# A change to a kernel

A Trainium2 kernel in raw Bass. Each change is traced through the code before it is run; then its result is given, and at the end why.

## The inputs

From the reference program:

~~~python
kernel_name = 'mk_flamingo_gated_d4_seqx_r8_39d388'
~~~

The reference program's inputs, by name, type and shape:

~~~text
x: float32 [32, 64, 128]
ctx_768: float32 [32, 64, 96]
g_xattn: float32 [4]
g_ffn: float32 [4]
L0_xattn_Wq: float32 [128, 128]
L0_xattn_bq: float32 [128]
L0_xattn_Wk: float32 [96, 128]
L0_xattn_bk: float32 [128]
L0_xattn_Wv: float32 [96, 128]
L0_xattn_bv: float32 [128]
L0_ffn_w_gate: float32 [512, 128]
L0_ffn_w_up: float32 [512, 128]
L0_ffn_w_down: float32 [128, 512]
L1_xattn_ln1_g: float32 [128]
L1_xattn_ln1_b: float32 [128]
L1_xattn_ln2_g: float32 [96]
L1_xattn_ln2_b: float32 [96]
L1_xattn_Wq: float32 [128, 128]
L1_xattn_bq: float32 [128]
L1_xattn_Wk: float32 [96, 128]
L1_xattn_bk: float32 [128]
L1_xattn_Wv: float32 [96, 128]
L1_xattn_bv: float32 [128]
L1_xattn_Wo: float32 [128, 128]
L1_xattn_bo: float32 [128]
L1_ffn_gate_w: float32 [16, 128]
L1_ffn_w1: float32 [16, 128, 128]
L1_ffn_w2: float32 [16, 128, 128]
L1_ffn_shared_gu: float32 [256, 128]
L1_ffn_shared_down: float32 [128, 128]
L2_xattn_Wq: float32 [128, 128]
L2_xattn_Wk: float32 [96, 128]
L2_xattn_Wv: float32 [96, 128]
L2_xattn_Wo: float32 [128, 128]
L2_xattn_bo: float32 [128]
L2_ffn_w_gate: float32 [128, 8]
L2_ffn_w1: float32 [8, 128, 256]
L2_ffn_w3: float32 [8, 128, 256]
L2_ffn_w2: float32 [8, 256, 128]
L3_xattn_w_q: float32 [128, 128]
L3_xattn_b_q: float32 [128]
L3_xattn_w_k: float32 [96, 128]
L3_xattn_b_k: float32 [128]
L3_xattn_w_v: float32 [96, 128]
L3_xattn_b_v: float32 [128]
L3_xattn_w_o: float32 [128, 128]
L3_xattn_b_o: float32 [128]
L3_ffn_Wg: float32 [8, 128]
L3_ffn_W1: float32 [8, 352, 128]
L3_ffn_W2: float32 [8, 352, 128]
L3_ffn_W3: float32 [8, 128, 352]
~~~

## The kernel

This version passes the check below. Parts that the changes do not touch are left out, as marked.

~~~python
from contextlib import ExitStack
import numpy as np
import concourse.bass as bass
from concourse import mybir
F32 = mybir.dt.float32
BF16 = mybir.dt.bfloat16
U32 = mybir.dt.uint32
I32 = mybir.dt.int32
ALU = mybir.AluOpType
ACT = mybir.ActivationFunctionType
AX = mybir.AxisListType
P = 128
SEQS, LEN, DIM = 32, 64, 128
CTX = 96
TILES = SEQS * LEN // P
GROUPS = TILES // 4
EPS = 1e-5
HEADS, HEAD = 16, 8
INNER = 512
ROUND = 1.5 * 2.0 ** 23
FAR = -1.0e30
ATT_DEPTH = 8
QFF_DEPTH = 6
C_IDENT, C_HEAD, C_VALUE, C_SEQ, C_IOTA, C_END = 0, 128, 132, 260, 388, 404
# ... lines 25 to 33 left out
class Tile:
    def __init__(self, pair, r, least_pair):
        self.t = pair * 2 + r
        self.par = r % 2
        self.half = pair + r // 2
        self.least = least_pair * 2 + r
def tile_steps(eng, body, depth):
    def steps(pair, least, ends):
        for r in range(2):
            def at(d, r=r):
                tile = Tile(pair, r - d, least)
                if ends and not 0 <= tile.t < TILES:
                    return None
                return tile
            body(at)
    first = (depth + 3) // 2
    for pair in range(first):
        steps(pair, pair, True)
    with eng.Fori(first, TILES // 2) as pair:
        steps(pair, first, False)
    for pair in range(TILES // 2, (TILES + depth + 1) // 2):
        steps(pair, pair, True)
def build(nc, a, out, stop_after=8):
    with ExitStack() as ctx:
        def sb(name, shape, dt=F32):
            return ctx.enter_context(nc.sbuf_tensor(name, shape, dt))
        def sem(name):
            return ctx.enter_context(nc.semaphore(name))
# ... lines 62 to 75 left out
        key_bias4 = sb("key_bias4", [P, 4, 4])
        ctx_nat = sb("ctx_nat", [P, 2, P])
        ctx_norm = sb("ctx_norm", [P, 2, P])
        ctx_all = sb("ctx_all", [P, TILES, CTX])
        xn_all = sb("xn_all", [P, TILES, P])
        stats = sb("stats", [P, 2, TILES, 6])
# ... lines 82 to 101 left out
        on = sb("on", [P, 2, P])
# ... lines 103 to 126 left out
        v1 = xT
        gate_nat = sb("gate_nat", [16, 2, P])
        gate_w = sb("gate_w", [P, 3, 16])
        logit = sb("logit", [P, TILES, 16])
        cent = sb("cent", [P, TILES, 16])
        ex = sb("ex", [P, TILES, 16])
        rmax = sb("rmax", [P, TILES])
        rz = sb("rz", [P, TILES])
        rzi = sb("rzi", [P, TILES])
        best = sb("best", [P, TILES, 8])
        besti = sb("besti", [P, TILES, 8], U32)
        bestf = sb("bestf", [P, TILES, 8])
        wk = sb("wk", [P, TILES, 4])
        hit = sb("hit", [P, TILES, 16])
        hitw = sb("hitw", [P, TILES, 16])
        ew = sb("ew", [P, TILES, 17])
        w_nat = sb("w_nat", [P, 2, 3, 384])
        w_up = sb("w_up", [P, 2, 2, 384])
        w_dn = sb("w_dn", [P, 2, 3, P])
        sg = sb("sg", [P, 2, 512])
        h = sb("h", [P, 2, 3, 512])
        ps = ctx.enter_context(nc.psum_tensor("ps", [P, 8, 512], F32))
        p_score = ps[:, 0:4, 0:256]
        p_oT = ps[:, 4, 0:P]
        p_o = ps[:, 5, 0:288].rearrange("p (m b c) -> p m b c", m=8, b=2)
        p_in = ps[:, 6, 0:256]
        p_qk = ps[:, 6, 0:256]
        p_v = ps[:, 7, 0:256]
        p_y = ps[:, 7, 0:P]
        setup_loaded, later_loaded = sem("setup_loaded"), sem("later_loaded")
        x_loaded, ctx_all_loaded, q_loaded = sem("x_loaded"), sem("ctx_all_loaded"), sem("q_loaded")
        setup_const = sem("setup_const")
        setup_zero = sem("setup_zero")
        setup_pad = sem("setup_pad")
        setup_done, later_done = sem("setup_done"), sem("later_done")
        gates_done = sem("gates_done")
        ctx_loaded = [sem("ctx_loaded0"), sem("ctx_loaded1")]
        ln_link = sem("ln_link")
        xn_ready = sem("xn_ready")
        xnn_ready = sem("xnn_ready")
        row_done, row_copied, x_biased = sem("row_done"), sem("row_copied"), sem("x_biased")
        x_stats, ctx_stats, moe_stats = sem("x_stats"), sem("ctx_stats"), sem("moe_stats")
        in_turned, in_copied = sem("in_turned"), sem("in_copied")
        qk_projected, v_projected = sem("qk_projected"), sem("v_projected")
        qk_copied, v_copied = sem("qk_copied"), sem("v_copied")
        scored, top_ready, centered, exped = sem("scored"), sem("top_ready"), sem("centered"), sem("exped")
        p_turned, p_copied_act, p_copied_dve = sem("p_turned"), sem("p_copied_act"), sem("p_copied_dve")
        attended, sum_inverted, normed = sem("attended"), sem("sum_inverted"), sem("normed")
        o_turned, o_copied, y_done = sem("o_turned"), sem("o_copied"), sem("y_done")
        x_done = sem("x_done")
        qw_step, qw_rounded, qw_turned, qw_copied = sem("qw_step"), sem("qw_rounded"), sem("qw_turned"), sem("qw_copied")
        q_gu_ready, hs_top, hs_floor, q_stats = sem("q_gu_ready"), sem("hs_top"), sem("hs_floor"), sem("q_stats")
        q_down = sem("q_down")
        xq_ready, xq_turned, xq_copied = sem("xq_ready"), sem("xq_turned"), sem("xq_copied")
        gu_ready, silu_done, hid_ready = sem("gu_ready"), sem("silu_done"), sem("hid_ready")
        hs_ready, hq_scaled, hq_ready = sem("hs_ready"), sem("hq_scaled"), sem("hq_ready")
        hq_turned, hq_copied = sem("hq_turned"), sem("hq_copied")
        moe_xn, x_turned, x_copied = sem("moe_xn"), sem("x_turned"), sem("x_copied")
        gate_turned, gate_copied = sem("gate_turned"), sem("gate_copied")
        logits_done, logits_copied = sem("logits_done"), sem("logits_copied")
        route_link, route_asked, route_exp = sem("route_link"), sem("route_asked"), sem("route_exp")
        w_loaded = [sem("w_loaded0"), sem("w_loaded1")]
        w_turned, w_copied = sem("w_turned"), sem("w_copied")
        units_up, units_silu, units_h = sem("units_up"), sem("units_silu"), sem("units_h")
        moe_y, moe_used = sem("moe_y"), sem("moe_used")
        stored = sem("stored")
        x_d = a["x"].rearrange("(t b) s d -> t (b s) d", b=2)
        ctx_d = a["ctx_768"].rearrange("(t b) s d -> t (b s) d", b=2)
        out_d = out.rearrange("(t b) s d -> (b s) t d", b=2)
        class Moe:
            def __init__(self, layer, experts, shared, pieces, turned):
                self.layer, self.experts, self.shared = layer, experts, shared
                self.pieces, self.turned = pieces, turned
                self.passes = experts + shared
                self.units = 4 * len(pieces)
        MOES = {1: Moe(1, 16, 1, [(0, 128)], True),
                2: Moe(2, 8, 0, [(0, 128), (128, 128)], False),
                3: Moe(3, 8, 0, [(0, 128), (128, 128), (256, 96)], True)}
        base_units, base_passes, base_turned, base_loads = {}, {}, {}, {}
        u = p_ = tn = 0
        for L, m in MOES.items():
            base_units[L], base_passes[L], base_turned[L] = u, p_, tn
            u += m.units * m.passes
            p_ += m.passes
            tn += m.passes if m.turned else 0
        LOADS = {1: 2, 2: 3, 3: 7}
        def loads_of(L, n):
            return 3 if L == 1 and n == 0 else LOADS[L]
        for par in range(2):
            c = 0
            for L, m in MOES.items():
                base_loads[L, par] = c
                c += sum(loads_of(L, n) for n in range(par, m.passes, 2))
        def loads_until(L, n, half):
            extra = 1 if L == 1 and n.par == 0 else 0
            return (half + 1) * LOADS[L] + base_loads[L, n.par] + extra
        def x_ready(eng, sub, tile=None):
            if sub == 0:
                return
            L = (sub - 1) // 2
            if sub % 2 == 0 and L >= 1:
                eng.wait_ge(moe_used, 4 * (base_passes[L] + MOES[L].passes))
            else:
                base = {1: 0, 2: 16, 3: 32, 5: 48, 7: 64}[sub]
                eng.wait_ge(x_done, base + (TILES if tile is None else tile.t + 1))
        xn_base = {0: 0, 4: 16, 6: 32}
        x_done_base = {0: 0, 1: 16, 2: 32, 4: 48, 6: 64}
        class Att:
            def __init__(self, L):
                self.L, self.sub, self.base = L, 2 * L, 16 * L
                self.multi = L >= 2
                self.mbase = 16 * (L - 2)
                self.obase = 16 * (L - 1)
                self.scale = [1.0, P ** -0.5, HEAD ** -0.5, HEAD ** -0.5][L]
                self.p_oT, self.p_y, self.p_qk = (p_oT, p_y, p_qk) if self.multi else (ps[:, 1, 0:P], ps[:, 2, 0:P], ps[:, 3, 0:256])
        ATT = [Att(L) for L in range(4)]
        def free_again(eng, s, base, tile, lag, per=1):
            if base + per * (tile.least - lag + 1) > 0:
                eng.wait_ge(s, base + per * (tile.t - lag + 1))
        def att_sync(sp, A, later=None):
            if later:
                later()
            def body(at):
                if (i := at(0)) is not None:
                    free_again(sp, in_turned, A.base, i, 2)
                    sp.dma_start(ctx_nat[:, i.par, 0:CTX], ctx_d[i.t]).then_inc(ctx_loaded[i.par], 16)
            if A.L != 1:
                tile_steps(sp, body, 0)
        def att_vector(dve, A):
            x_ready(dve, A.sub)
            if A.L == 0:
                qff_scales(dve)
                dve.wait_ge(ctx_all_loaded, 16)
            else:
                if A.L == 1:
                    dve.wait_ge(q_stats, TILES)
                else:
                    dve.wait_ge(moe_stats, 4 * (A.L - 1))
                norm_roots(dve, 0)
            dve.wait_ge(row_done, A.L + 1)
            dve.tensor_scalar(bias_row[:, :], ps[:, 7, 0:P], gates[:, A.L:A.L + 1], None, ALU.mult).then_inc(row_copied, 1)
            dve.wait_ge(row_copied, A.L + 1)
            if A.L == 1:
                second = moments[:, 2, :, 1]
                linked_ln(dve, dve.tensor_tensor(second, moments[:, 0, :, 1], rstd[:, 0, :], ALU.mult))
                linked_ln(dve, dve.tensor_tensor(second, second, rstd[:, 0, :], ALU.mult))
                norm_roots(dve, 2)
                linked_ln(dve, dve.tensor_tensor(rstd[:, 2, :], rstd[:, 2, :], rstd[:, 0, :], ALU.mult))
            def body(at):
                if A.multi and (i := at(5)) is not None:
                    dve.wait_ge(p_turned, A.base + i.t + 1)
                    free_again(dve, attended, A.base, i, 2)
                    dve.tensor_copy(probT[:, i.par, 4:8, :], ps[:, 5, :].rearrange("p (m q) -> p m q", q=P)).then_inc(p_copied_dve, 1)
                if A.L >= 1 and (i := at(7)) is not None:
                    dve.wait_ge(y_done, A.obase + i.t + 1)
                    dve.wait_ge(x_biased, A.base + i.t + 1)
                    dve.scalar_tensor_tensor(x[:, i.t, :], A.p_y, gates[:, A.L:A.L + 1], x[:, i.t, :],
                                             ALU.mult, ALU.add).then_inc(x_done, 1)
                if (i := at(0)) is not None:
                    free_again(dve, in_turned, A.base, i, 2)
                    if A.L != 1:
                        norm_tile(dve, A.sub, i)
                    else:
                        r = i.par
                        dve.tensor_scalar(xnn[:, r, :], x[:, i.t, :], moments[:, 0, i.t, 0:1], rstd[:, 2, bass.ds(i.t, 1)],
                                          ALU.subtract, ALU.mult)
                        dve.tensor_scalar(ctx_norm[:, r, 0:CTX], ctx_all[:, i.t, :], moments[:, 1, i.t, 0:1],
                                          rstd[:, 1, bass.ds(i.t, 1)], ALU.subtract, ALU.mult).then_inc(xnn_ready, 1)
                if (i := at(4)) is not None:
# ... lines 296 to 348 left out
                if (i := at(2)) is not None:
                    dve.wait_ge(in_turned, A.base + i.t + 1)
                    dve.tensor_tensor(x[:, i.t, :], x[:, i.t, :], bias_row[:, :], ALU.add).then_inc(x_biased, 1)
                if A.L == 0 and (i := at(0)) is not None:
                    dve.bn_stats(stats[:, 1, i.t, :], ctx_all[:, i.t, :]).then_inc(ctx_stats, 1)
                if (i := at(8)) is not None:
                    dve.wait_ge(x_done, x_done_base[A.sub] + i.t + 1)
                    tile_stats(dve, i, A.base)
            tile_steps(dve, body, ATT_DEPTH)
        ln_links = [0]
        def linked_ln(dve, ins):
# ... lines 360 to 362 left out
        def tile_stats(dve, i, base):
            dve.bn_stats(stats[:, 0, i.t, :], x[:, i.t, :]).then_inc(x_stats, 1)
# ... lines 365 to 368 left out
        def norm_roots(dve, first, last=None):
# ... lines 370 to 377 left out
            some = slice(first, last + 1)
            root, var, half, guess = rstd[:, some, :], nr_a[:, some, :], nr_t[:, some, :], nr_i[:, some, :]
            linked(dve.tensor_scalar(var, moments[:, some, :, 1], EPS, None, ALU.add))
            linked(dve.tensor_scalar(guess, var.bitcast(I32), 1, None, ALU.arith_shift_right))
            linked(dve.tensor_scalar(root.bitcast(I32), guess, -1.0, float(0x5F3759DF), ALU.mult, ALU.add))
            for _ in range(3):
                linked(dve.tensor_tensor(half, var, root, ALU.mult))
                linked(dve.scalar_tensor_tensor(half, half, -0.5, root, ALU.mult, ALU.mult))
                linked(dve.scalar_tensor_tensor(root, half, 1.5, root, ALU.add, ALU.mult))
        def norm_tile(dve, sub, i):
            dve.tensor_scalar(xn[:, i.par, :], x[:, i.t, :], moments[:, 0, i.t, 0:1], rstd[:, 0, bass.ds(i.t, 1)],
                              ALU.subtract, ALU.mult).then_inc(xn_ready, 1)
        def att_scalar(act, A):
            def body(at):
                if (i := at(5)) is not None:
                    act.wait_ge(p_turned, A.base + i.t + 1)
                    free_again(act, attended, A.base, i, 2)
                    if A.multi:
                        act.copy(probT[:, i.par, 0:4, :], ps[:, 4, :].rearrange("p (m q) -> p m q", q=P)).then_inc(p_copied_act, 1)
                    else:
                        act.copy(probT[:, i.par, 0, :], ps[:, 4, 0:P]).then_inc(p_copied_act, 1)
                if (i := at(1)) is not None:
                    r = i.par
                    act.wait_ge(in_turned, A.base + i.t + 1)
                    free_again(act, v_projected, A.base, i, 2)
                    if A.L == 1:
                        act.activation(inT[:, r, 0, :], p_in[:, 0:P], ACT.Identity, bias=ln_col[:, 1:2], scale=ln_col[:, 0:1])
                        act.activation(inT[:, r, 1, :], p_in[:, P:2 * P], ACT.Identity, bias=ln_col[:, 3:4],
                                       scale=ln_col[:, 2:3]).then_inc(in_copied, 1)
                    elif A.multi:
                        act.copy(inT[:, r, 0, :], p_in[:, 0:P])
                        act.copy(ctx2[:, r, :, :, :], p_in[:, P:2 * P].rearrange("p (b k) -> p b k", b=2).unsqueeze(2)
                                 .broadcast_to([P, 2, 2, LEN])).then_inc(in_copied, 1)
                    else:
                        act.copy(inT[:, r, :, :], p_in.rearrange("p (a q) -> p a q", a=2)).then_inc(in_copied, 1)
                if A.L >= 1 and (i := at(6)) is not None:
                    act.wait_ge(o_turned, A.obase + i.t + 1)
                    free_again(act, y_done, A.obase, i, 2)
                    act.copy(oT[:, i.par, :], A.p_oT).then_inc(o_copied, 1)
                if (i := at(4)) is not None:
                    r = i.par
                    act.wait_ge(centered, A.base + i.t + 1)
                    if A.multi:
                        act.activation(prob[:, r, :], prob[:, r, :], ACT.Exp, scale=A.scale).then_inc(exped, 1)
                    else:
                        free_again(act, sum_inverted, A.base, i, 2)
                        act.activation(prob[:, r, 0:P], prob[:, r, 0:P], ACT.Exp, bias=top[:, r, 0:1],
                                       accum_out=rsum[:, r, 0:1]).then_inc(exped, 1)
                if (i := at(2)) is not None:
                    r = i.par
                    act.wait_ge(qk_projected, A.base + i.t + 1)
                    free_again(act, scored, A.base, i, 2)
                    if not A.multi:
                        act.activation(qT[:, r, :], A.p_qk[:, 0:P], ACT.Identity, bias=att_col[:, A.L, 0:1])
                    if A.multi:
                        for g in range(4):
                            rows = slice(32 * g, 32 * g + 32)
                            act.activation(qz[rows, r, g, :], A.p_qk[rows, 0:P], ACT.Identity, bias=att_col[rows, A.L, 0:1])
                        for n in range(4):
                            last = act.activation(kx[:, r, :, n, :], A.p_qk[:, P:2 * P].rearrange("p (b k) -> p b k", b=2),
                                                  ACT.Identity, bias=key_bias4[:, A.L, n:n + 1], scale=head_mask[:, n:n + 1])
                        last.then_inc(qk_copied, 1)
                    else:
                        act.activation(kT[:, r, :], A.p_qk[:, P:2 * P], ACT.Identity, bias=att_col[:, A.L, 1:2]).then_inc(qk_copied, 1)
            tile_steps(act, body, ATT_DEPTH)
        def att_tensor(pe, A):
            wq, wk_, wv, wo = (att_w[:, A.L, n, :] for n in range(4))
            def body(at):
                if (i := at(5)) is not None:
                    r = i.par
                    pe.wait_ge(exped, A.base + i.t + 1)
                    free_again(pe, p_copied_act, A.base, i, 1)
                    if A.multi:
                        free_again(pe, o_copied, A.obase, i, 2)
                        free_again(pe, normed, A.base, i, 1)
                        for m in range(8):
                            last = pe.transpose(ps[:, 4 + m // 4, P * (m % 4):P * (m % 4) + P], prob[:, r, P * m:P * m + P], ident)
                    else:
                        last = pe.transpose(ps[:, 4, 0:P], prob[:, r, 0:P], ident)
                    last.then_inc(p_turned, 1)
                if A.L >= 1 and (i := at(7)) is not None:
                    pe.wait_ge(o_copied, A.obase + i.t + 1)
                    if A.multi:
                        v = at(3)
                        pe.wait_ge(v_copied, A.base + (v.t + 1 if v is not None else TILES))
                    free_again(pe, x_done, x_done_base[A.sub], i, 1)
                    pe.matmul(A.p_y, oT[:, i.par, :], wo, start=True, stop=True).then_inc(y_done, 1)
                if (i := at(1)) is not None:
                    r = i.par
                    if A.L == 1:
                        pe.wait_ge(xnn_ready, i.t + 1)
                    else:
                        pe.wait_ge(xn_ready, xn_base[A.sub] + i.t + 1)
                        pe.wait_ge(ctx_loaded[r], 16 * (8 * (A.L - (A.L > 1)) + i.half + 1))
                    if A.multi:
                        free_again(pe, qk_copied, A.base, i, 2)
                    free_again(pe, in_copied, A.base, i, 1)
                    pe.transpose(p_in[:, 0:P], (xnn if A.L == 1 else xn)[:, r, :], ident)
                    pe.transpose(p_in[:, P:2 * P], (ctx_norm if A.L == 1 else ctx_nat)[:, r, :], ident).then_inc(in_turned, 1)
                if A.L >= 1 and (i := at(6)) is not None:
                    pe.wait_ge(normed, A.base + i.t + 1)
                    if A.multi:
                        p = at(5)
                        pe.wait_ge(p_copied_act, A.base + (p.t + 1 if p is not None else TILES))
                    free_again(pe, o_copied, A.obase, i, 1)
                    pe.transpose(A.p_oT, on[:, i.par, :], ident).then_inc(o_turned, 1)
                def project(i):
                    r = i.par
                    n = at(1) if A.multi else i
                    pe.wait_ge(in_copied, A.base + (n.t + 1 if n is not None else TILES))
                    free_again(pe, qk_copied, A.base, i, 1)
                    pe.matmul(A.p_qk[:, 0:P], wq, inT[:, r, 0, :], start=True, stop=True)
                    keys = ctx2[:, r, :, 0, :] if A.multi else inT[:, r, 1, :]
                    pe.matmul(A.p_qk[:, P:2 * P], wk_, keys, start=True, stop=True).then_inc(qk_projected, 1)
                if not A.multi and (i := at(2)) is not None:
                    project(i)
                if (i := at(5)) is not None:
                    r = i.par
                    pe.wait_ge(p_copied_act, A.base + i.t + 1)
                    pe.wait_ge(v_copied, A.base + i.t + 1)
                    if A.multi:
                        pe.wait_ge(p_copied_dve, A.mbase + i.t + 1)
                        for m in range(8):
                            last = pe.matmul(p_o[:, m, :, :], probT[:, r, m, :], vx[:, i.t, :, m, :], start=True, stop=True)
                    else:
                        free_again(pe, x_done if A.L == 0 else normed, A.base, i, 1)
                        last = pe.matmul(ps[:, 5, 0:P], probT[:, r, 0, :], v1[:, i.t, :], start=True, stop=True)
                    last.then_inc(attended, 1)
                if A.multi and (i := at(2)) is not None:
                    project(i)
                if (i := at(2)) is not None:
# ... lines 509 to 536 left out
            pe.wait_ge(row_copied, A.L + 1)
            tile_steps(pe, body, ATT_DEPTH)
        Q_G, Q_U, Q_T, Q_Y = (0, 1), (2, 3), 4, 6
        p16 = ps[:, 4:6, :].rearrange("p b n -> p (b n)").bitcast(BF16)
        p_xq = p16[:, 0:P]
        p_hq = p16[:, 1024:1024 + 512]
        def qff_scales(dve):
# ... lines 544 to 553 left out
            linked(dve.tensor_scalar(q_mean[:, 6:7], q_mean[:, 2:3], gates[:, 4:5], None, ALU.mult))
        def qff_round_weights(pool):
            link = [0]
            def linked(ins):
                link[0] += 1
                ins.then_inc(qw_rounded, 1)
                pool.wait_ge(qw_rounded, link[0])
            pool.wait_ge(qw_step, 3)
            for n in range(3):
                linked(pool.tensor_scalar(q_tmp[:, n, :], q_nat[:, n, :], q_scale[:, n:n + 1], 1.0, ALU.mult, ALU.min))
                linked(pool.tensor_scalar(q_tmp[:, n, :], q_tmp[:, n, :], -1.0, ROUND, ALU.max, ALU.add))
                linked(pool.tensor_scalar(q_int[:, n, :], q_tmp[:, n, :], -ROUND, None, ALU.add))
        def qff_vector(dve):
            dve.wait_ge(x_stats, TILES)
# ... lines 568 to 584 left out
            dve.wait_ge(q_gu_ready, 1)
            def body(at):
                if (i := at(5)) is not None:
                    dve.wait_ge(q_down, i.t + 1)
                    dve.wait_ge(hs_ready, 2 * i.t + 2)
                    dve.scalar_tensor_tensor(x[:, i.t, :], ps[:, Q_Y + i.par, 0:P], hs_down[:, bass.ds(i.t, 1)], x[:, i.t, :],
                                             ALU.mult, ALU.add).then_inc(x_done, 1)
                if (i := at(3)) is not None:
                    r = i.par
                    dve.wait_ge(hq_scaled, i.t + 1)
                    free_again(dve, hq_turned, 0, i, 2)
                    dve.tensor_scalar(hq[:, r, :], hq_t[:, r, :], -ROUND, None, ALU.add).then_inc(hq_ready, 1)
                if (i := at(1)) is not None:
                    r = i.par
                    dve.wait_ge(silu_done, i.t + 1)
                    free_again(dve, hq_scaled, 0, i, 2)
                    dve.scalar_tensor_tensor(hid[:, r, :], ps[:, Q_U[r], :], q_gu[:, i.t, 1:2], sil[:, r, :],
                                             ALU.mult, ALU.mult).then_inc(hid_ready, 1)
                if (i := at(1)) is not None:
                    r = i.par
                    dve.wait_ge(hid_ready, i.t + 1)
                    dve.tensor_reduce(hs_col[:, r, 0:1], hid[:, r, :], AX.X, ALU.max, apply_absolute_value=True).then_inc(hs_top, 1)
                if (i := at(6)) is not None:
                    dve.wait_ge(x_done, 16 + i.t + 1)
                    dve.bn_stats(stats[:, 0, i.t, :], x[:, i.t, :]).then_inc(q_stats, 1)
                if (i := at(1)) is not None:
                    r = i.par
                    dve.wait_ge(hs_top, i.t + 1)
                    dve.tensor_scalar(hs_col[:, r, 1:2], hs_col[:, r, 0:1], EPS, 1.0 / 127.0, ALU.max, ALU.mult).then_inc(hs_floor, 1)
                if (i := at(1)) is not None:
                    r = i.par
                    dve.wait_ge(hs_floor, i.t + 1)
                    dve.reciprocal(hs_inv[:, r:r + 1], hs_col[:, r, 1:2]).then_inc(hs_ready, 1)
                    dve.tensor_scalar(hs_down[:, bass.ds(i.t, 1)], hs_col[:, r, 1:2], q_mean[:, 6:7], None, ALU.mult).then_inc(hs_ready, 1)
            tile_steps(dve, body, QFF_DEPTH)
        def qff_turn_weights(act):
            for n in range(3):
                act.wait_ge(qw_turned, n + 2)
                act.copy(qw[:, n, :], p16[:, 1024 * (n % 2):1024 * (n % 2) + 512]).then_inc(qw_copied, 1)
        def qff_scalar(act):
            for g in range(4):
                act.wait_ge(xq_turned, g + 1)
                act.copy(xqT[:, 4 * g:4 * g + 4, :], p16[:, 1024 * (g % 2):1024 * (g % 2) + 512].rearrange("p (t q) -> p t q", q=P)).then_inc(xq_copied, 1)
            act.wait_ge(q_gu_ready, 1)
            def body(at):
                if (i := at(2)) is not None:
                    r = i.par
                    act.wait_ge(hs_ready, 2 * i.t + 2)
                    free_again(act, hq_ready, 0, i, 2)
                    act.activation(hq_t[:, r, :], hid[:, r, :], ACT.Identity, bias=round_col[:, 0:1], scale=hs_inv[:, r:r + 1]).then_inc(hq_scaled, 1)
                if (i := at(0)) is not None:
                    r = i.par
                    act.wait_ge(gu_ready, i.t + 1)
                    free_again(act, hid_ready, 0, i, 2)
                    act.activation(sil[:, r, :], ps[:, Q_G[r], :], ACT.Silu, scale=q_gu[:, i.t, 0:1]).then_inc(silu_done, 1)
                if (i := at(3)) is not None:
                    act.wait_ge(hq_turned, i.t + 1)
                    free_again(act, q_down, 0, i, 2)
                    act.copy(hqT[:, i.par, :, :], p_hq.rearrange("p (c q) -> p c q", q=P)).then_inc(hq_copied, 1)
            tile_steps(act, body, QFF_DEPTH)
        round_col = sb("round_col", [P, 1])
        def qff_sum_tensor(pe):
            pe.wait_ge(qw_step, 1)
            pe.matmul(ps[:, 3, 0:4], ones[:, :], q_sum[:, 0:4], start=True, stop=True).then_inc(qw_turned, 1)
        def qff_prepare_tensor(pe):
            for n in range(3):
                pe.wait_ge(qw_rounded, 3 * n + 3)
                if n == 2:
                    pe.wait_ge(qw_copied, 1)
                for c in range(4):
                    src = q_int[:, n, P * c:P * c + P]
                    last = pe.transpose(p16[:, 1024 * (n % 2) + P * c:1024 * (n % 2) + P * c + P], src, ident16[:, :])
                last.then_inc(qw_turned, 1)
        def qff_tensor(pe):
            x_ready(pe, 1)
            pe.wait_ge(qw_copied, 3)
            for g in range(4):
                pe.wait_ge(xq_ready, g + 1)
                if g >= 2:
                    pe.wait_ge(xq_copied, g - 1)
                for j in range(4):
                    last = pe.transpose(p16[:, 1024 * (g % 2) + P * j:1024 * (g % 2) + P * j + P], xq[:, 4 * g + j, :], ident16[:, :])
                last.then_inc(xq_turned, 1)
            pe.wait_ge(xq_copied, 4)
            def body(at):
                if (i := at(0)) is not None:
                    r = i.par
                    free_again(pe, hid_ready, 0, i, 2)
                    pe.matmul(ps[:, Q_G[r], :], xqT[:, i.t, :], qw[:, 0, :], start=True, stop=True)
                    pe.matmul(ps[:, Q_U[r], :], xqT[:, i.t, :], qw[:, 1, :], start=True, stop=True).then_inc(gu_ready, 1)
                if (i := at(4)) is not None:
                    r = i.par
                    pe.wait_ge(hq_copied, i.t + 1)
                    free_again(pe, x_done, 16, i, 2)
                    for c in range(4):
                        last = pe.matmul(ps[:, Q_Y + r, 0:P], hqT[:, r, c, :], qw[:, 2, P * c:P * c + P], start=(c == 0), stop=(c == 3))
                    last.then_inc(q_down, 1)
                if (i := at(3)) is not None:
                    pe.wait_ge(hq_ready, i.t + 1)
                    free_again(pe, hq_copied, 0, i, 1)
                    for c in range(4):
                        last = pe.transpose(p_hq[:, P * c:P * c + P], hq[:, i.par, P * c:P * c + P], ident16[:, :])
                    last.then_inc(hq_turned, 1)
            tile_steps(pe, body, QFF_DEPTH)
        BANK_T, BANK_G, BANK_U, BANK_Y = 0, (2, 3), (4, 5), (6, 7)
        class Pass:
            def __init__(self, n, par, half, least):
                self.n, self.par, self.half, self.least = n, par, half, least
            def next(self):
                return Pass(self.n + 1, 1 - self.par, self.half + self.par, self.least + 1)
        def expert_passes(eng, M, body):
            def fixed(n):
                body(Pass(n, n % 2, n // 2, n), n + 1 < M.passes)
            fixed(0)
            fixed(1)
            ends = (M.passes - 1) // 2
            with eng.Fori(1, ends) as pair:
                for r in range(2):
                    body(Pass(pair * 2 + r, r, pair, 2 + r), True)
            for n in range(2 * ends, M.passes):
                fixed(n)
        def weights_sync(sp, M, n, more=True):
            L, r = M.layer, n.par
            if L == 2:
                wait_free(sp, moe_y, 4 * base_passes[L], 4, n)
                for k, name in enumerate(("L2_ffn_w1", "L2_ffn_w3")):
                    sp.dma_start(w_up[:, r, k, 0:256], a[name][n.n]).then_inc(w_loaded[r], 16)
                sp.dma_start(w_dn[:, r, 0:2, :], a["L2_ffn_w2"][n.n].rearrange("(c p) d -> p c d", p=P)).then_inc(w_loaded[r], 16)
                return
            if L == 3 and n.least >= 2:
                wait_free(sp, w_turned2, 0, 1, n)
            else:
                wait_free(sp, w_turned, base_turned[L], 1, n)
            if L == 1:
                if isinstance(n.n, int) and n.n == 0:
                    gu = a["L1_ffn_shared_gu"]
                    sp.dma_start(w_nat[:, r, 0, 0:P], gu[0:P, :]).then_inc(w_loaded[r], 16)
                    sp.dma_start(w_nat[:, r, 1, 0:P], gu[P:2 * P, :]).then_inc(w_loaded[r], 16)
                    sp.dma_start(w_nat[:, r, 2, 0:P], a["L1_ffn_shared_down"]).then_inc(w_loaded[r], 16)
                else:
                    sp.dma_start(w_nat[:, r, 0, 0:P], a["L1_ffn_w1"][n.n - 1]).then_inc(w_loaded[r], 16)
                    sp.dma_start(w_nat[:, r, 2, 0:P], a["L1_ffn_w2"][n.n - 1]).then_inc(w_loaded[r], 16)
                return
            for k, name in enumerate(("L3_ffn_W1", "L3_ffn_W2")):
                for c, (off, size) in enumerate(M.pieces):
                    sp.dma_start(w_nat[0:size, r, k, P * c:P * c + P], a[name][n.n, off:off + size, :]).then_inc(w_loaded[r], 16)
            sp.dma_start(w_nat[:, r, 2, 0:352], a["L3_ffn_W3"][n.n]).then_inc(w_loaded[r], 16)
        def wait_free(eng, s, base, per, n, lag=2):
            if base + per * (n.least - lag + 1) > 0:
                eng.wait_ge(s, base + per * (n.n - lag + 1))
        def moe_sync(sp, M):
            L = M.layer
            if L == 2:
                sp.wait_ge(moe_y, 4 * base_passes[2])
                sp.wait_ge(w_copied, base_turned[2])
            expert_passes(sp, M, lambda n, more: weights_sync(sp, M, n))
        def turn_weights(pe, M, n):
            L, r = M.layer, n.par
            if not M.turned:
                return
            pe.wait_ge(w_loaded[r], 16 * loads_until(L, n, n.half))
            wait_free(pe, w_copied, base_turned[L], 1, n, 1)
            shared = L == 1 and isinstance(n.n, int) and n.n == 0
            if L == 3:
                for k in range(2):
                    for c, (off, size) in enumerate(M.pieces):
                        pe.transpose(ps[:, BANK_T + k, off:off + size], w_nat[0:size, r, k, P * c:P * c + P], ident[0:size, 0:size])
                last = pe.transpose(ps[:, BANK_T, 352:480], w_nat[:, r, 2, 0:P], ident)
                last = pe.transpose(ps[:, BANK_T + 1, 352:480], w_nat[:, r, 2, P:2 * P], ident)
                last.then_inc(w_turned, 1)
            else:
                last = pe.transpose(ps[:, BANK_T, 0:P], w_nat[:, r, 0, 0:P], ident)
                if shared:
                    last = pe.transpose(ps[:, BANK_T, P:2 * P], w_nat[:, r, 1, 0:P], ident)
                last = pe.transpose(ps[:, BANK_T + 1, 0:P], w_nat[:, r, 2, 0:P], ident)
                last.then_inc(w_turned, 1)
        def moe_tensor(pe, M):
            L, nc_ = M.layer, len(M.pieces)
            ub, yb, sub = base_units[L], 4 * base_passes[L], 2 * L + 1
            x_ready(pe, sub)
            if L != 2:
                k = 0 if L == 1 else 1
                pe.transpose(ps[:, 7, 0:16], gate_nat[:, k, :], ident[0:16, 0:16]).then_inc(gate_turned, 1)
                pe.wait_ge(gate_copied, k + 1)
            for g in range(4):
                pe.wait_ge(moe_xn, 4 * (L - 1) + g + 1)
                if g >= 2:
                    pe.wait_ge(x_copied, 4 * (L - 1) + g - 1)
                for j in range(4):
                    last = pe.transpose(ps[:, BANK_G[g % 2], P * j:P * j + P], xn_all[:, 4 * g + j, :], ident)
                last.then_inc(x_turned, 1)
            for g in range(4):
                pe.wait_ge(x_copied, 4 * (L - 1) + g + 1)
                for t in range(4 * g, 4 * g + 4):
                    last = pe.matmul(ps[:, BANK_Y[1], 16 * t:16 * t + 16], xT[:, t, :], gate_w[:, L - 1, :], start=True, stop=True)
            last.then_inc(logits_done, 1)
            turn_weights(pe, M, Pass(0, 0, 0, 0))
            def body(n, more):
                r = n.par
                if M.turned:
                    pe.wait_ge(w_copied, base_turned[L] + n.n + 1)
                else:
                    pe.wait_ge(w_loaded[r], 16 * loads_until(L, n, n.half))
                up = L != 1 or (isinstance(n.n, int) and n.n == 0)
                def down(g):
                    pe.wait_ge(units_h, ub + M.units * n.n + nc_ * (g + 1))
                    if g == 1 and isinstance(n.n, int) and n.n == 0:
                        pe.wait_ge(logits_copied, L)
                    wait_free_group(pe, moe_used, yb, n, g, 2)
                    for j in range(4):
                        for c, (off, size) in enumerate(M.pieces):
                            last = pe.matmul(ps[:, BANK_Y[g % 2], P * j:P * j + P], h[0:size, g % 2, c, P * j:P * j + P],
                                             w_dn[0:size, r, c, :], start=(c == 0), stop=(c == nc_ - 1))
                    last.then_inc(moe_y, 1)
                for g in range(4):
                    for c, (off, size) in enumerate(M.pieces):
                        k = g * nc_ + c
                        if ub + M.units * n.least + k - 1 > ub:
                            pe.wait_ge(units_h, ub + M.units * n.n + k - 1)
                        s = k % 2
                        rhs = xT[:, 4 * g:4 * g + 4, :].rearrange("p t q -> p (t q)")
                        last = pe.matmul(ps[0:size, BANK_G[s], :], w_up[:, r, 0, off:off + size], rhs, start=True, stop=True)
                        if up:
                            last = pe.matmul(ps[0:size, BANK_U[s], :], w_up[:, r, 1, off:off + size], rhs, start=True, stop=True)
                        last.then_inc(units_up, 1)
                    if g:
                        down(g - 1)
                if more:
                    turn_weights(pe, M, n.next())
                down(3)
            expert_passes(pe, M, body)
        def wait_free_group(eng, s, base, n, g, lag):
            if base + 4 * n.least + g - lag + 1 > 0:
                eng.wait_ge(s, base + 4 * n.n + g - lag + 1)
        def moe_scalar(act, M):
            L, nc_ = M.layer, len(M.pieces)
            ub, yb = base_units[L], 4 * base_passes[L]
            if L != 2:
                k = 0 if L == 1 else 1
# ... lines 824 to 831 left out
            if L < 3:
# ... lines 833 to 835 left out
                else:
                    act.activation(rz[:, :], rmax[:, :], ACT.Tanh, scale=0.5).then_inc(route_exp, 1)
            def body(n, more):
                r = n.par
                up = L != 1 or (isinstance(n.n, int) and n.n == 0)
                for g in range(4):
                    for c, (off, size) in enumerate(M.pieces):
                        k = g * nc_ + c
                        act.wait_ge(units_up, ub + M.units * n.n + k + 1)
                        if up:
                            if ub + M.units * n.least + k - 1 > 0:
                                act.wait_ge(units_h, ub + M.units * n.n + k - 1)
                            act.activation(sg[0:size, k % 2, :], ps[0:size, BANK_G[k % 2], :], ACT.Silu).then_inc(units_silu, 1)
                        else:
                            wait_free_group(act, moe_y, yb, n, g, 2)
                            act.activation(h[0:size, g % 2, c, :], ps[0:size, BANK_G[k % 2], :], ACT.Silu).then_inc(units_h, 1)
                if more:
                    copy_weights(act, M, n.next())
            expert_passes(act, M, body)
        def copy_weights(act, M, n):
            L, r = M.layer, n.par
            if not M.turned:
                return
            act.wait_ge(w_turned, base_turned[L] + n.n + 1)
            wait_free(act, moe_y, 4 * base_passes[L], 4, n)
            if L == 3:
                act.copy(w_up[:, r, 0, 0:352], ps[:, BANK_T, 0:352])
# ... lines 863 to 875 left out
        def turn_weights(pe, M, n):
            plain_turn(pe, M, n)
            if M.layer == 3:
                pe.wait_ge(w_part, n.n + 1)
                pe.transpose(ps[0:96, BANK_T, 0:P], w_nat[:, n.par, 2, 256:352], ident).then_inc(w_turned2, 1)
        def moe_vector(dve, M):
            L, nc_ = M.layer, len(M.pieces)
            ub, yb, sub = base_units[L], 4 * base_passes[L], 2 * L + 1
            K, E = {1: 4, 2: 2, 3: 2}[L], M.experts
            dve.wait_ge(x_stats, 16 * (L + 1))
# ... lines 886 to 938 left out
            link_base[L + 1] = link[0]
            def body(n, more):
                up = L != 1 or (isinstance(n.n, int) and n.n == 0)
                def add(g):
                    dve.wait_ge(moe_y, yb + 4 * n.n + g + 1)
                    wait_free(dve, moe_used, yb + g, 4, n, 1) if n.least else None
                    for j in range(4):
                        t = 4 * g + j
                        last = dve.scalar_tensor_tensor(x[:, t, :], ps[:, BANK_Y[g % 2], P * j:P * j + P], ew[:, t, bass.ds(n.n, 1)],
                                                        x[:, t, :], ALU.mult, ALU.add)
                    last.then_inc(moe_used, 1)
                    if not more and L < 3:
                        dve.wait_ge(moe_used, yb + 4 * n.n + g + 1)
                        for t in range(4 * g, 4 * g + 4):
                            last = dve.bn_stats(stats[:, 0, t, :], x[:, t, :])
                        last.then_inc(moe_stats, 1)
                for g in range(4):
                    for c, (off, size) in enumerate(M.pieces):
                        k = g * nc_ + c
                        if up:
                            dve.wait_ge(units_silu, sb_[L] + M.units * n.n + k + 1)
                            wait_free_group(dve, moe_y, yb, n, g, 2)
                            dve.tensor_tensor(h[0:size, g % 2, c, :], sg[0:size, k % 2, :], ps[0:size, BANK_U[k % 2], :],
                                              ALU.mult).then_inc(units_h, 1)
                    if g:
                        add(g - 1)
                add(3)
            expert_passes(dve, M, body)
        link_base = {1: 0}
        sb_ = {1: 0, 2: 4, 3: 4 + 8 * 8}
        NAMES = {0: ("L0_xattn_Wq", "L0_xattn_Wk", "L0_xattn_Wv", None),
# ... lines 970 to 972 left out
        COLS = [(0, 0, "L0_xattn_bq"), (0, 1, "L0_xattn_bk"), (1, 0, "L1_xattn_bq"), (1, 1, "L1_xattn_bk"),
                (3, 0, "L3_xattn_b_q"), (3, 1, "L3_xattn_b_k")]
        ROWS = [(0, 0, "L0_xattn_bv"), (1, 0, "L1_xattn_bv"), (1, 1, "L1_xattn_bo"), (2, 1, "L2_xattn_bo"),
                (3, 0, "L3_xattn_b_v"), (3, 1, "L3_xattn_b_o")]
        SETUP = 16 * (3 + 3 + 3)
        LATER = 16 * (12 + 4 + 5 + 4 + 3 + 3)
# ... lines 979 to 982 left out
        def setup_sync(sp):
# ... lines 984 to 988 left out
            def weights(L):
                for k, name in enumerate(NAMES[L]):
                    if name:
                        rows = P if k in (0, 3) else CTX
                        load(att_w[0:rows, L, k, :], a[name])
                for l, k, name in COLS:
# ... lines 995 to 1000 left out
            load(const[:, :], a["const"])
            sp.dma_start(ctx_all[:, :, :], a["ctx_768"].rearrange("(t b) s d -> (b s) t d", b=2)).then_inc(ctx_all_loaded, 16)
            load(gates[:, 0:4], row("g_xattn").broadcast_to([P, 4]))
            load(gates[:, 4:8], row("g_ffn").broadcast_to([P, 4]))
# ... lines 1005 to 1009 left out
            sp.dma_start(q_nat[:, 2, :], a["L0_ffn_w_down"]).then_inc(q_loaded, 16)
            n[0], signal[0] = 0, later_loaded
            def later():
                for L in range(1, 4):
                    weights(L)
                for L, name in ((1, "L1_xattn_bv"), (3, "L3_xattn_b_v"), (0, "L0_xattn_bv")):
                    load(value_col[:, L:L + 1], column(name))
                load(ln_col[:, 0:1], column("L1_xattn_ln1_g"))
                load(ln_col[:, 1:2], column("L1_xattn_ln1_b"))
                load(ln_col[0:CTX, 2:3], column("L1_xattn_ln2_g"))
                load(ln_col[0:CTX, 3:4], column("L1_xattn_ln2_b"))
                load(gate_nat[:, 0, :], a["L1_ffn_gate_w"])
                load(gate_nat[0:8, 1, :], a["L3_ffn_Wg"])
                load(gate_w[:, 1, 0:8], a["L2_ffn_w_gate"])
                assert n[0] == LATER, (n, LATER)
            return later
        def setup_pool(pool):
            pool.memset(att_w[:, :, :, :], 0.0)
            pool.memset(att_col[:, :, :], 0.0)
            pool.memset(ones[:, :], 1.0)
            pool.memset(ln_col[:, :], 0.0)
            pool.memset(gate_nat[:, :, :], 0.0)
            pool.memset(gate_w[:, :, :], 0.0).then_inc(setup_zero, 3)
            pool.memset(ctx_nat[:, :, :], 0.0)
            pool.memset(ctx_norm[:, :, :], 0.0)
            pool.memset(round_col[:, :], ROUND)
            pool.memset(q_sum[:, :], 0.0)
            pool.memset(qz[:, :, :, :], 0.0)
            pool.memset(vx[:, :, :, :, :], 0.0).then_inc(setup_pad, 1)
        def setup_norms(dve):
            dve.wait_ge(x_loaded, 16)
            all_stats(dve, x)
            norm_roots(dve, 0)
        def setup_vector(dve):
            dve.wait_ge(setup_loaded, SETUP)
            dve.wait_ge(setup_pad, 1)
            dve.tensor_copy(ident16[:, :], ident).then_inc(setup_done, 1)
            dve.tensor_copy(vx[:, :, :, :, 16:18].rearrange("p t b m j -> p (t b) m j"),
                            value_mask.rearrange("p (m j e) -> p m j e", j=2, e=HEAD)[:, :, :, 0].unsqueeze(1)
                            .broadcast_to([P, 2 * TILES, 8, 2]))
        def later_pool(pool):
            pool.wait_ge(later_loaded, LATER)
            for L in range(2, 4):
                pool.tensor_scalar(key_bias4[:, L, :], head_mask, att_col[:, L, 1:2], None, ALU.mult)
            for L in (1, 3):
                ins = pool.tensor_scalar(value_bias[:, L, :], ones[:, :], value_col[:, L:L + 1], None, ALU.mult)
            ins.then_inc(later_done, 1)
        block = ctx.enter_context(nc.Block())
        @block.sync
        def _(sp):
            later = setup_sync(sp)
            sp.wait_ge(setup_pad, 1)
            for L in range(4):
                if 2 * L < stop_after:
                    att_sync(sp, ATT[L], later if L == 0 else None)
                if L and 2 * L + 1 < stop_after:
                    moe_sync(sp, MOES[L])
            for g in range(4):
                if stop_after == 8:
                    sp.wait_ge(moe_used, 4 * (base_passes[3] + 7) + g + 1)
                else:
                    x_ready(sp, stop_after)
                sp.dma_start(out_d[:, 4 * g:4 * g + 4, :], x[:, 4 * g:4 * g + 4, :]).then_inc(stored, 16)
            sp.wait_ge(stored, 64)
        @block.gpsimd
        def _(pool):
            setup_pool(pool)
            qff_round_weights(pool)
            later_pool(pool)
        @block.scalar
        def _(act):
            act.wait_ge(setup_loaded, SETUP)
            act.activation(gates[:, :], gates[:, :], ACT.Tanh).then_inc(gates_done, 1)
            for L in range(4):
                if 2 * L < stop_after:
                    att_scalar(act, ATT[L])
                if L == 0:
                    act.wait_ge(later_loaded, LATER)
                    act.wait_ge(later_done, 1)
                    qff_turn_weights(act)
                if 2 * L + 1 < stop_after:
                    qff_scalar(act) if L == 0 else moe_scalar(act, MOES[L])
        @block.tensor
        def _(pe):
            pe.wait_ge(setup_loaded, SETUP)
            pe.wait_ge(setup_pad, 1)
            for L in range(4):
                if 2 * L < stop_after:
                    att_tensor(pe, ATT[L])
                if L == 0:
                    x_ready(pe, 1)
                    pe.wait_ge(later_loaded, LATER)
                    pe.wait_ge(later_done, 1)
                    pe.wait_ge(setup_done, 1)
                    qff_prepare_tensor(pe)
                if 2 * L + 1 < stop_after:
                    qff_tensor(pe) if L == 0 else moe_tensor(pe, MOES[L])
        @block.vector
        def _(dve):
            setup_norms(dve)
            setup_vector(dve)
            dve.wait_ge(gates_done, 1)
            for L in range(4):
                if 2 * L < stop_after:
                    att_vector(dve, ATT[L])
                if 2 * L + 1 < stop_after:
                    qff_vector(dve) if L == 0 else moe_vector(dve, MOES[L])
_INS = ["x", "ctx_768", "g_xattn", "g_ffn",
        "L0_xattn_Wq", "L0_xattn_bq", "L0_xattn_Wk", "L0_xattn_bk", "L0_xattn_Wv", "L0_xattn_bv",
        "L0_ffn_w_gate", "L0_ffn_w_up", "L0_ffn_w_down",
        "L1_xattn_ln1_g", "L1_xattn_ln1_b", "L1_xattn_ln2_g", "L1_xattn_ln2_b",
        "L1_xattn_Wq", "L1_xattn_bq", "L1_xattn_Wk", "L1_xattn_bk", "L1_xattn_Wv", "L1_xattn_bv",
        "L1_xattn_Wo", "L1_xattn_bo",
        "L1_ffn_gate_w", "L1_ffn_w1", "L1_ffn_w2", "L1_ffn_shared_gu", "L1_ffn_shared_down",
        "L2_xattn_Wq", "L2_xattn_Wk", "L2_xattn_Wv", "L2_xattn_Wo", "L2_xattn_bo",
        "L2_ffn_w_gate", "L2_ffn_w1", "L2_ffn_w3", "L2_ffn_w2",
        "L3_xattn_w_q", "L3_xattn_b_q", "L3_xattn_w_k", "L3_xattn_b_k", "L3_xattn_w_v", "L3_xattn_b_v",
        "L3_xattn_w_o", "L3_xattn_b_o",
        "L3_ffn_Wg", "L3_ffn_W1", "L3_ffn_W2", "L3_ffn_W3"]
STOP = 8
def kernel(**inputs):
    import numpy as _np
    import concourse.bacc as _bacc
    from concourse import mybir as _mybir
    from concourse.bass_utils import run_bass_kernel_spmd as _run
    nc = _bacc.Bacc("TRN2", target_bir_lowering=False, num_devices=1)
    arrays, aps = {}, {}
    for name in _INS + ["const"]:
        a = constants() if name == "const" else _np.ascontiguousarray(inputs[name])
        arrays[f"in_{name}_dram"] = a
        aps[name] = nc.dram_tensor(f"in_{name}_dram", a.shape, _mybir.dt.from_np(a.dtype), kind="ExternalInput").ap()
    out = nc.dram_tensor("out_0_dram", (SEQS, LEN, DIM), F32, kind="ExternalOutput").ap()
# ... lines 1142 to 1145 left out
~~~

## The check

Each version is built for the chip and then run in the instruction-level simulator with its race detector on. The run must end, and the outputs must be finite and agree with the reference within bounds. A version can fail by a data race, a semaphore race, a deadlock, NaN or inf, wrong values, a read of memory that it has not written, or a refusal by the build. The simulator fills memory that was never written with NaN and refuses most reads of bytes that still belong to an earlier tile. The race detector takes semaphore waits and drains, with what follows from them, as order. Queue order serves between TensorE's matmuls and transposes, except in the row-tile case below; on another engine it does not order a compute instruction's write after an earlier compute instruction's read, whatever the distance. It also counts as data races, when nothing orders them, two engines on one PSUM bank and 32-partition quadrant, reads included; two matmuls from different row tiles of one tiling mode into one bank and quadrant; and two Pool instructions in which different Q7 cores both read or both write the same 16 partitions, the cores being counted from each operand's start partition. A wait on an engine's compute instruction covers its earlier compute instructions. Most reads of SBUF or PSUM bytes last written under another tensor's name are refused, padding included.

## Change 1, to the kernel above

~~~diff
--- before.py
+++ after.py
@@ -161,6 +161,7 @@
         setup_done, later_done = sem("setup_done"), sem("later_done")
         gates_done = sem("gates_done")
         ctx_loaded = [sem("ctx_loaded0"), sem("ctx_loaded1")]
+        ctx_placed = sem("ctx_placed")
         ln_link = sem("ln_link")
         xn_ready = sem("xn_ready")
         xnn_ready = sem("xnn_ready")
@@ -243,15 +244,18 @@
         def free_again(eng, s, base, tile, lag, per=1):
             if base + per * (tile.least - lag + 1) > 0:
                 eng.wait_ge(s, base + per * (tile.t - lag + 1))
-        def att_sync(sp, A, later=None):
-            if later:
-                later()
+        def att_sync(sp, A):
             def body(at):
                 if (i := at(0)) is not None:
                     free_again(sp, in_turned, A.base, i, 2)
                     sp.dma_start(ctx_nat[:, i.par, 0:CTX], ctx_d[i.t]).then_inc(ctx_loaded[i.par], 16)
-            if A.L != 1:
-                tile_steps(sp, body, 0)
+            tile_steps(sp, body, 0)
+        def att_pool(pool, A):
+            def body(at):
+                if (i := at(0)) is not None:
+                    free_again(pool, in_turned, A.base, i, 2)
+                    pool.tensor_copy(ctx_nat[:, i.par, 0:CTX], ctx_all[:, i.t, :]).then_inc(ctx_placed, 1)
+            tile_steps(pool, body, 0)
         def att_vector(dve, A):
             x_ready(dve, A.sub)
             if A.L == 0:
@@ -468,7 +472,10 @@
                         pe.wait_ge(xnn_ready, i.t + 1)
                     else:
                         pe.wait_ge(xn_ready, xn_base[A.sub] + i.t + 1)
-                        pe.wait_ge(ctx_loaded[r], 16 * (8 * (A.L - (A.L > 1)) + i.half + 1))
+                        if A.L == 0:
+                            pe.wait_ge(ctx_loaded[r], 16 * (i.half + 1))
+                        else:
+                            pe.wait_ge(ctx_placed, A.mbase + i.t + 1)
                     if A.multi:
                         free_again(pe, qk_copied, A.base, i, 2)
                     free_again(pe, in_copied, A.base, i, 1)
@@ -737,6 +744,8 @@
             if L == 2:
                 sp.wait_ge(moe_y, 4 * base_passes[2])
                 sp.wait_ge(w_copied, base_turned[2])
+            if L == 3:
+                sp.wait_ge(moe_y, 4 * base_passes[3])
             expert_passes(sp, M, lambda n, more: weights_sync(sp, M, n))
         def turn_weights(pe, M, n):
             L, r = M.layer, n.par
@@ -1060,8 +1069,9 @@
             later = setup_sync(sp)
             sp.wait_ge(setup_pad, 1)
             for L in range(4):
-                if 2 * L < stop_after:
-                    att_sync(sp, ATT[L], later if L == 0 else None)
+                if L == 0:
+                    att_sync(sp, ATT[0])
+                    later()
                 if L and 2 * L + 1 < stop_after:
                     moe_sync(sp, MOES[L])
             for g in range(4):
@@ -1076,16 +1086,20 @@
             setup_pool(pool)
             qff_round_weights(pool)
             later_pool(pool)
+            for L in (2, 3):
+                if 2 * L < stop_after:
+                    att_pool(pool, ATT[L])
         @block.scalar
         def _(act):
             act.wait_ge(setup_loaded, SETUP)
             act.activation(gates[:, :], gates[:, :], ACT.Tanh).then_inc(gates_done, 1)
             for L in range(4):
+                if L == 1:
+                    act.wait_ge(later_loaded, LATER)
+                    act.wait_ge(later_done, 1)
                 if 2 * L < stop_after:
                     att_scalar(act, ATT[L])
                 if L == 0:
-                    act.wait_ge(later_loaded, LATER)
-                    act.wait_ge(later_done, 1)
                     qff_turn_weights(act)
                 if 2 * L + 1 < stop_after:
                     qff_scalar(act) if L == 0 else moe_scalar(act, MOES[L])
@@ -1094,13 +1108,14 @@
             pe.wait_ge(setup_loaded, SETUP)
             pe.wait_ge(setup_pad, 1)
             for L in range(4):
+                if L == 1:
+                    pe.wait_ge(later_loaded, LATER)
+                    pe.wait_ge(later_done, 1)
                 if 2 * L < stop_after:
                     att_tensor(pe, ATT[L])
                 if L == 0:
+                    pe.wait_ge(setup_done, 1)
                     x_ready(pe, 1)
-                    pe.wait_ge(later_loaded, LATER)
-                    pe.wait_ge(later_done, 1)
-                    pe.wait_ge(setup_done, 1)
                     qff_prepare_tensor(pe)
                 if 2 * L + 1 < stop_after:
                     qff_tensor(pe) if L == 0 else moe_tensor(pe, MOES[L])
~~~

### Trace

1. Hunks in order.
 - A semaphore `ctx_placed` is added.
 - `att_sync` loses `later` and the `A.L != 1` test. A new `att_pool` copies `ctx_all[:, i.t, :]` into `ctx_nat[:, i.par, 0:CTX]` on Pool.
 - PE waits on `ctx_loaded` only in layer 0, and on `ctx_placed` at `A.mbase + i.t + 1` in layers 2 and 3.
 - `moe_sync` for L == 3 gains `sp.wait_ge(moe_y, 4 * base_passes[3])`.
 - SP runs `att_sync(ATT[0])`, then `later()`, with no attention loads in layers 2 and 3.
 - Pool runs `att_pool` for L = 2, 3 after `later_pool`.
 - Act and PE move their `later_loaded`/`later_done` waits from the end of layer 0 attention to the start of layer 1. PE's `setup_done` now precedes `x_ready`.

2. Trip counts of `att_pool`. Depth 0 gives first = 3//2 = 1: pair 0 is unrolled, Fori covers 1..7, and the tail range(8, 8) is empty. That is 16 tiles, each incrementing `ctx_placed` by one. `mbase` is 0 for L2 and 16 for L3. PE waits for 1..16 and then 17..32, and Pool supplies 32 increments in order from one engine. The numbers match, and no increment of another source can meet these waits.

3. Is `ctx_nat` free when Pool writes? `free_again(pool, in_turned, A.base, i, 2)` with base 32 waits for in_turned >= 32 + t - 1.
 - L2 t = 0: 31. Layer 0 contributed 16, layer 1 another 16. The last reader of slot 0 was layer 0 tile 14, at count 15; layer 1 reads `ctx_norm` instead.
 - t = 1: 32. t = 8: 39, which is tile 6 turned, the last user of slot 0. t = 15: 46, tile 13 turned.
 - L3 t = 0: 47, meaning L2 tile 14 is turned; t = 1: 48, tile 15.
 Each write follows its slot's last PE read. The layer 0 DMA write is ordered too, because PE waited on `ctx_loaded` before that read.

4. Is the Pool read of `ctx_all` ordered after its load, given that Pool has no `ctx_all_loaded` wait? DVE executes `dve.wait_ge(ctx_all_loaded, 16)` in layer 0. It later increments `xnn_ready`, PE waits for `xnn_ready` before layer 1 transposes, and those raise in_turned past 16. Pool requires at least 31, so the chain reaches it. The printed lines show no later writer of `ctx_all`; DVE only reads it.

5. Same values? `ctx_all` is loaded with "(t b) s d -> (b s) t d", so `[:, t, :]` has the rows of `ctx_d[t]`, "t (b s) d". Both are F32 with 96 columns. Columns 96..127 of `ctx_nat` stay zero from Pool's memset, which PE waited for through `setup_pad`. The bytes agree.

6. Is the copy legal on Pool, and what of its neighbours? Both operands are SBUF, F32, 128 partitions from partition 0. The Trainium skill's GPSIMD page gives core k partitions 16k..16k+15 and warns that consecutive Pool instructions do not synchronise the cores. Here each core touches only its own 16 partitions in every copy. Copies to one slot (t and t+2) are separated by an in_turned wait that depends on PE having consumed the earlier copy. The preceding `later_pool` instructions write `key_bias4` and `value_bias`, not these bytes.

7. Moved `later()`: can layer 0 need it? The SETUP sum is const, two gates, three layer 0 weights, two columns and one row = 9 loads, so layer 0's own data is in the setup group. LATER: layers 1, 2, 3 give 8 + 5 + 8 = 21, plus three value columns, four `ln_col` and three gate loads, = 31, equal to 12+4+5+4+3+3. The printed layer 0 attention ran before any wait on `later_loaded`. Lines 509 to 536 are left out and cannot be judged, but the old PE and Act waits stood after them.

8. Cycle check. SP in layer 0 waits for in_turned up to 14. PE supplies that from `xn_ready` and `ctx_loaded`. SP then issues `later()`. Pool reaches `later_pool` after rounding, which needs `qw_step` from DVE's layer 0 start. PE's FFN preparation needs `qw_rounded`, which precedes `later_pool`. `att_pool` follows `later_pool`, and layer 1 on PE needs `later_done`, also before it. No cycle appears.

9. Which uses fall between the old and new positions of the removed waits? Act `qff_turn_weights` waits `qw_turned`, n+2; PE's sum gives 1 and each transposed group one more. Bank 4 and bank 5 alternate, and n == 2 waits for `qw_copied` 1. `qff_scalar` reads `round_col`, written by Pool under `setup_pad`; DVE and PE waited for that and Act follows their semaphores. PE's `ident16` keeps `setup_done`. In layer 1, Act and PE wait for both later semaphores before `ln_col`, `att_w[:, 1]` and `att_col`. DVE's printed row scaling waits for `row_done`, which PE raises after those waits. `value_bias` use on PE lies in left-out lines. Banks 4 and 5 are entered after `x_ready(pe, 1)`, that is x_done 16, still before `qff_prepare_tensor`.

10. SP no longer paces itself by attention loads, so do weight loads run too early? base_passes are 0, 17, 25.
 - L2: waits moe_y >= 68 and w_copied >= 17 remain. All 17 layer 1 passes have read `w_up` and `w_dn`, and Act has finished writing them. n = 1 waits 68 again; n = 2 waits 72, after pass 0.
 - L3: `wait_free(sp, w_turned, 17, 1, n)` at n = 0 asks only 16, while layer 1's last pass, 16, uses slot 0 and gives 17. SP already passed w_copied >= 17, and the new wait moe_y >= 100 also lies past it. n = 1 asks 17; n = 2 asks `w_turned2` >= 1.

11. Could the earlier L3 increments meet an L2 `w_loaded` wait? moe_y reaches 100 only after every L2 pass finished, hence after every PE wait for L2 loads. Likewise L2 increments start after 68. During L2 and L3 attention nothing printed touches `w_nat`, `w_up` or `w_dn`. The early prefetch is therefore closed by the added line.

12. PE's layer 0 wait `16 * (i.half + 1)` equals the former expression with A.L = 0: tile 14 has half 7, so 128, and eight DMAs per slot give 128. No further `ctx_loaded` increments exist.

13. Weighing: no fault was met in the printed code. The riskiest new access is Pool's write into `ctx_nat` beside PE's reads; `free_again(pool, in_turned, A.base, i, 2)` and `pe.wait_ge(ctx_placed, ...)` close both directions. The SP prefetch is closed by the moe_y 100 wait. What remains uncertain is a left-out line that might rely on the moved waits. The forecast is a pass.

Verdict before the run: it passes the check (chance of passing: 88 in 100).

### Result

The version passed the check.

## Why change 1 passed

A near version failed with a semaphore race:

~~~text
SemaphoreRace: SP (I-215) increments semaphore 173:w_loaded0 from 496 to 512 and is not ordered after PE (I-4609)'s wait for it >= 496, which can be met by SP (I-207) (incremented it to 464), SP (I-208) (incremented it to 480), SP (I-209) (incremented it to 496) and also by SP (I-208) (incremented it to 480), SP (I-209) (incremented it to 496) and this update: on hardware the wait may pass after either.
~~~

From that version to this one:

~~~diff
--- before.py
+++ after.py
@@ -745,4 +745,6 @@
                 sp.wait_ge(moe_y, 4 * base_passes[2])
                 sp.wait_ge(w_copied, base_turned[2])
+            if L == 3:
+                sp.wait_ge(moe_y, 4 * base_passes[3])
             expert_passes(sp, M, lambda n, more: weights_sync(sp, M, n))
         def turn_weights(pe, M, n):
~~~

The easiest place to break was `w_loaded0`, which weight loads of layers 1, 2 and 3 all increment. For even passes the base counts are 0, 19 and 31 loads. PE's wait for layer 2's pass 6 is therefore 16 * (12 + 19) = 496, and layer 3's first load raises the semaphore from 496 to 512. Those are the numbers in the message.

In the kernel before the change SP ran layer 3's `att_sync` before `moe_sync`. Its `free_again(sp, in_turned, A.base, i, 2)` asks 48 at tile 1, which layer 2 attention already gives, and 49 at tile 2, which PE reaches only in layer 3 attention, past every layer 2 weight wait. The change removes that call. Without it SP's last layer 2 wait is `moe_y` >= 92, which covers passes 0 to 5 but not pass 6.

`sp.wait_ge(moe_y, 4 * base_passes[3])` asks 4 * 25 = 100, so all eight layer 2 passes are finished before layer 3 loads start. The near version lacks only this line.

The deciding rule is the message's: a wait must not be satisfiable by different sets of increments. The Trainium skill's DMA page agrees that completions of two DMAs in flight on one semaphore can fill the count before the first has landed. For layer 2, `sp.wait_ge(moe_y, 4 * base_passes[2])` already stood.

On a chip. No chip run of this version is shown, and a pass in the simulator leaves that open.

The trace in hindsight. Steps 10 and 11 decided it: step 10 found that SP "no longer paces itself by attention loads", and step 11 asked whether layer 3 increments could meet a layer 2 `w_loaded` wait and closed it with `moe_y` at 100. Step 13 names the Pool write into `ctx_nat` as riskiest, but also keeps the prefetch and its closing line.

Steps 7, 8 and 9 lean partly on left-out lines: the contents of the setup group, the source of `qw_step`, the place of `row_done`, and uses of `value_bias`. The pass settles for the checker that no left-out line needed the moved `later_loaded` and `later_done` waits earlier.

To carry over. When a change removes transfers whose waits also held back a queue's later loads, check each semaphore those loads share with an earlier phase: the next phase's first increment must be ordered after the last wait of that phase, or after the increments that this wait counted.
